# A change to a kernel

A Trainium2 kernel in raw Bass. Each change is traced through the code before it is run; then its result is given, and at the end why.

## The inputs

From the reference program:

~~~python
kernel_name = 'mk_xattn_ffn_d1_seqx_r2_7a18c0'
~~~

The reference program's inputs, by name, type and shape:

~~~text
x: float32 [16, 512, 512]
ctx_1024: float32 [16, 77, 512]
mask_Bx1xSxS2_ik0: int32 [16, 1, 512, 77]
L0_xattn_w_q: float32 [512, 512]
L0_xattn_b_q: float32 [512]
L0_xattn_w_k: float32 [512, 512]
L0_xattn_b_k: float32 [512]
L0_xattn_w_v: float32 [512, 512]
L0_xattn_b_v: float32 [512]
L0_xattn_w_out: float32 [512, 512]
L0_xattn_b_out: float32 [512]
L0_ffn_ln_gamma: float32 [512]
L0_ffn_ln_beta: float32 [512]
L0_ffn_fc1_q: int32 [512, 2048]
L0_ffn_fc1_scales: float32 [4, 2048]
L0_ffn_fc1_bias: float32 [2048]
L0_ffn_fc2_q: int32 [2048, 512]
L0_ffn_fc2_scales: float32 [16, 512]
L0_ffn_fc2_bias: float32 [512]
~~~

## The kernel

This version passes the check below. Parts that the changes do not touch are left out, as marked.

~~~python
from contextlib import ExitStack
import concourse.bass as bass
from concourse import mybir
F32 = mybir.dt.float32
F32R = mybir.dt.float32r
I32 = mybir.dt.int32
ALU = mybir.AluOpType
ACT = mybir.ActivationFunctionType
AX = mybir.AxisListType
P = 128
HI, LO = 0, 1
PASSES = ((HI, HI), (HI, LO), (LO, HI))
BATCH, SEQ, DM = 16, 512, 512
KEYS = 77
HEADS, DK = 16, 32
FF = 2048
EPS = 1e-5
ZERO_POINT = 128.0
SCALE = float(DK) ** -0.5
MASKED = -1.0e30
TT = SEQ // P
KT = DM // P
HG = P // DK
GK = HG * KEYS
NF = FF // P
CUTS = (0, 103, 206, GK)
CTX = BATCH * KEYS
CHUNK_B = 4
CHUNK = CHUNK_B * KEYS
LAST = BATCH - 1
LOADS = 4
def value_pieces():
    out = []
    for t in range(3):
        for j in range(HG):
            a, b = max(CUTS[t], j * KEYS), min(CUTS[t + 1], (j + 1) * KEYS)
            if a < b:
                out.append((t, a - CUTS[t], a - j * KEYS, b - a, j))
    return out
def wait(eng, sem, value):
    if isinstance(value, int) and value <= 0:
        return
    eng.wait_ge(sem, value)
def by_parity(b, par):
    return b - par if par else b
def one(ap, b):
    return ap[b:b + 1] if isinstance(b, int) else ap[bass.ds(b, 1)]
def keys_and_values(nc, outer, ctxT, wT, b_k, b_v, k_dram, v_dram, w_q, w_o, k_diag, v_diag):
    ROWS = [(r, min(P, CTX - r)) for r in range(0, CTX, P)]
    NR = len(ROWS)
    NC = BATCH // CHUNK_B
    with ExitStack() as ctx:
        def sb(name, shape, dt=F32):
            return ctx.enter_context(nc.sbuf_tensor(name, shape, dt))
        def sem(name):
            return ctx.enter_context(nc.semaphore(name))
# ... lines 57 to 66 left out
        bank = [ctx.enter_context(nc.psum_tensor(f"kv_bank{i}", [P, 512], F32)) for i in range(4)]
# ... lines 68 to 80 left out
        NK = NC * KT
        @block.sync
        def _(sp):
            def load_w(i):
                sp.dma_start(raw[i % 2][:, :, :], wT[i].rearrange("(k p) n -> p k n", p=P)).then_inc(w_in[i], 16)
            def load_ctx(c):
                sp.dma_start(ctx_raw[c % 2][:, :, :],
                             ctxT.rearrange("(k p) n -> p k n", p=P)[:, :, c * CHUNK:(c + 1) * CHUNK]
                             ).then_inc(c_in[c], 16)
            load_w(0)
            load_ctx(0)
            sp.dma_start(bk[:, :], b_k).then_inc(bias_in, 16)
            sp.dma_start(bv[:, :], b_v.partition_broadcast(P)).then_inc(bias_in, 16)
            load_ctx(1)
            load_w(1)
            for c in range(2, NC):
                sp.wait_ge(c_lo, c - 1)
                load_ctx(c)
            for i in range(2, 4):
                sp.wait_ge(w_lo, i - 1)
                load_w(i)
            for n in range(NK):
                c, g = n // KT, n % KT
                sp.wait_ge(k_lo, n + 1)
                for part in (HI, LO):
                    sp.dma_start(
                        k_dram[c * CHUNK_B:(c + 1) * CHUNK_B, :, part, g, :].rearrange("b p k -> p b k").bitcast(F32),
                        k_out[n % 2][:, part, :].rearrange("p (b k) -> p b k", k=KEYS).bitcast(F32),
                    ).then_inc(k_kept[n % 2], 16)
            for r, (row, rows) in enumerate(ROWS):
                sp.wait_ge(v_lo, r + 1)
                sp.dma_start(v_dram[row:row + rows, :].bitcast(F32),
                             v_out[r % 2][0:rows, :, :].rearrange("p t n -> p (t n)").bitcast(F32)
                             ).then_inc(v_kept[r % 2], 16)
            for i in range(2):
                sp.wait_ge(k_kept[i], 32 * (NK // 2))
                sp.wait_ge(v_kept[i], 16 * (NR // 2))
        @block.gpsimd
        def _(pool):
            nc.gpsimd.memset(k_diag[:, :, :, :].bitcast(F32), 0.0)
            nc.gpsimd.memset(v_diag[:, :, :, :, :].bitcast(F32), 0.0)
        @block.scalar
        def _(act):
            def hi_w(i):
                act.wait_ge(w_in[i], 16)
                nc.scalar.activation(split_to[i][:, HI, :, :], raw[i % 2][:, :, :], ACT.Copy,
                                     scale=factor[i]).then_inc(w_hi, 1)
            def hi_ctx(c):
                act.wait_ge(c_in[c], 16)
                nc.scalar.activation(ctx_s[:, HI, :, c * CHUNK:(c + 1) * CHUNK], ctx_raw[c % 2][:, :, :],
                                     ACT.Copy).then_inc(c_hi, 1)
            hi_w(0)
            hi_ctx(0)
            hi_ctx(1)
            hi_w(1)
            for c in range(2, NC):
                hi_ctx(c)
            act.wait_ge(bias_in, 32)
            for n in range(NK):
                c, g = n // KT, n % KT
                act.wait_ge(full, n + 1)
                if n >= 2:
                    act.wait_ge(k_kept[n % 2], 32 * (n // 2))
                nc.scalar.activation(k_out[n % 2][:, HI, :], bank[n % 4][:, 0:CHUNK], ACT.Identity,
                                     bias=bk[:, g:g + 1]).then_inc(k_hi, 1)
                if n in (4, 8):
                    hi_w(1 + n // 4)
            for r, (row, rows) in enumerate(ROWS):
                act.wait_ge(v_sum, r + 1)
                if r >= 2:
                    act.wait_ge(v_kept[r % 2], 16 * (r // 2))
                nc.scalar.activation(v_out[r % 2][0:rows, HI, :], v32[r % 2][0:rows, :], ACT.Copy).then_inc(v_hi, 1)
        @block.vector
        def _(dve):
            def lo_w(i):
                dve.wait_ge(w_hi, i + 1)
                nc.vector.scalar_tensor_tensor(
                    out=split_to[i][:, LO, :, :], in0=raw[i % 2][:, :, :], scalar=factor[i],
                    in1=split_to[i][:, HI, :, :].bitcast(F32), op0=ALU.mult, op1=ALU.subtract).then_inc(w_lo, 1)
            def lo_ctx(c):
                dve.wait_ge(c_hi, c + 1)
                cols = slice(c * CHUNK, (c + 1) * CHUNK)
                nc.vector.tensor_tensor(ctx_s[:, LO, :, cols], ctx_raw[c % 2][:, :, :],
                                        ctx_s[:, HI, :, cols].bitcast(F32), ALU.subtract).then_inc(c_lo, 1)
            lo_w(0)
            lo_ctx(0)
            lo_ctx(1)
            lo_w(1)
            for c in range(2, NC):
                lo_ctx(c)
            for n in range(NK):
                g = n % KT
                dve.wait_ge(k_hi, n + 1)
                nc.vector.scalar_tensor_tensor(
                    out=k_out[n % 2][:, LO, :], in0=bank[n % 4][:, 0:CHUNK], scalar=bk[:, g:g + 1],
                    in1=k_out[n % 2][:, HI, :].bitcast(F32), op0=ALU.add, op1=ALU.subtract).then_inc(k_lo, 1)
                if n in (4, 8):
                    lo_w(1 + n // 4)
            def lo_v(r):
                rows = ROWS[r][1]
                dve.wait_ge(v_hi, r + 1)
                nc.vector.tensor_tensor(v_out[r % 2][0:rows, LO, :], v32[r % 2][0:rows, :],
                                        v_out[r % 2][0:rows, HI, :].bitcast(F32), ALU.subtract).then_inc(v_lo, 1)
            for r, (row, rows) in enumerate(ROWS):
                dve.wait_ge(full, NK + r + 1)
                wait(dve, v_lo, r - 1)
                nc.vector.tensor_tensor(v32[r % 2][0:rows, :], bank[(NK + r) % 4][0:rows, :], bv[0:rows, :],
                                        ALU.add).then_inc(v_sum, 1)
                if r:
                    lo_v(r - 1)
            lo_v(NR - 1)
        @block.tensor
        def _(pe):
            for n in range(NK):
                c, g = n // KT, n % KT
                if n == 0:
                    pe.wait_ge(w_lo, 1)
                if g == 0:
                    pe.wait_ge(c_lo, c + 1)
                if n >= 4:
                    pe.wait_ge(k_lo, n - 3)
                for i, (s, m) in enumerate(PASSES):
                    for k in range(KT):
                        mm = nc.tensor.matmul(bank[n % 4][:, 0:CHUNK], w_k[:, s, k, g * P:(g + 1) * P],
                                              ctx_s[:, m, k, c * CHUNK:(c + 1) * CHUNK],
                                              start=(i == 0 and k == 0), stop=(i == 2 and k == KT - 1))
                mm.then_inc(full, 1)
            pe.wait_ge(w_lo, 2)
            for r, (row, rows) in enumerate(ROWS):
                if r < 4:
                    pe.wait_ge(k_lo, NK - 3 + r)
                else:
                    pe.wait_ge(v_sum, r - 3)
                for i, (s, m) in enumerate(PASSES):
                    for k in range(KT):
                        mm = nc.tensor.matmul(bank[(NK + r) % 4][0:rows, :], ctx_s[:, s, k, row:row + rows],
                                              w_v[:, m, k, :],
                                              start=(i == 0 and k == 0), stop=(i == 2 and k == KT - 1))
                mm.then_inc(full, 1)
def attention_order():
    work = [(f"Q{g}", 0) for g in range(KT)]
    tile = [(f"A{k}", b) for b in range(2) for k in range(KT)]
    for b in range(BATCH):
# ... lines 224 to 226 left out
        tile += [(f"T{g}{t}", b) for g in range(KT) for t in range(3)] + [(f"A{k}", b + 2) for k in range(KT)]
    work += [("O3", LAST - 1), ("V3", LAST)] + [(f"O{t}", LAST) for t in range(TT)]
    orders = {}
    for ring in (work, tile):
        orders.update({x: n for n, x in enumerate(x for x in ring if 0 <= x[1] < BATCH)})
    return orders
ORDER = attention_order()
PER_SEQ = {"Q": 12, "V": 12, "O": 12, "A": 16, "T": 16}
# ... lines 235 to 239 left out
def bank_of(what, b):
    return ORDER[(what, b if isinstance(b, int) else BATCH // 2)] % 2
def attention(nc, x, mask, b_q, b_o, ident_dram, k_dram, v_dram, x2_dram, w_q, w_o, k_diag, v_diag):
    with ExitStack() as ctx:
        def sb(name, shape, dt=F32):
            return ctx.enter_context(nc.sbuf_tensor(name, shape, dt))
        def sem(name):
            return ctx.enter_context(nc.semaphore(name))
# ... lines 248 to 271 left out
        score = ctx.enter_context(nc.psum_tensor("score", [P, TT, 512], F32))
        work = [ctx.enter_context(nc.psum_tensor(f"work{i}", [P, 512], F32)) for i in range(2)]
        tbank = [ctx.enter_context(nc.psum_tensor(f"tbank{i}", [P, 512], F32)) for i in range(2)]
# ... lines 275 to 288 left out
        def run(eng, start, body, end):
            start()
            body(0, 0)
            body(1, 1)
            with eng.Fori(1, BATCH // 2 - 1) as pair:
                body(pair * 2, 0)
                body(pair * 2 + 1, 1)
            body(BATCH - 2, 0)
            body(LAST, 1)
            end()
        def exists(b):
            return not isinstance(b, int) or 0 <= b < BATCH
        @block.sync
        def _(sp):
            def load_x(b):
                if exists(b):
                    if not (isinstance(b, int) and b == 0):
                        sp.wait_ge(t_full, ordinal("A3", b - 1) + 1)
                    sp.dma_start(x_sb[:, :, :], one(x, b).rearrange("o (t p) n -> (o p) t n", p=P)).then_inc(x_in, 16)
# ... lines 308 to 321 left out
            def load_v(b, par):
                if exists(b):
                    if not (isinstance(b, int) and b < 2):
                        sp.wait_ge(work_full, ordinal("V3", b - 2) + 1)
                    seqs = v_dram.rearrange("(b k) (m d) -> b k m d", k=KEYS, d=P)
# ... lines 327 to 342 left out
            def start():
                load_x(0)
                sp.dma_start(ident[:, :], ident_dram).then_inc(const_in, 16)
                sp.dma_start(bq_in[:, :], b_q).then_inc(const_in, 16)
                sp.dma_start(bo[:, :], b_o.partition_broadcast(P)).then_inc(const_in, 16)
                load_mask(0, 0)
                load_k(0, 0)
                load_x(1)
                load_k(1, 1)
                load_mask(1, 1)
                load_v(0, 0)
            def body(b, par):
                load_res(b - 1, 0)
                load_x(b + 2)
                load_res(b - 1, 1)
                load_res(b - 1, 2)
                load_k(b + 2, par)
                store_x2(b - 2, 3)
                load_v(b + 1, 1 - par)
                load_res(b - 1, 3)
                load_mask(b + 2, par)
                for t in range(3):
                    store_x2(b - 1, t)
            def end():
                store_x2(LAST - 1, 3)
                for t in range(TT):
                    load_res(LAST, t)
                for t in range(TT):
                    store_x2(LAST, t)
                for t in range(TT):
                    sp.wait_ge(x2_out[t], 16 * BATCH)
            run(sp, start, body, end)
        @block.gpsimd
        def _(pool):
            def finish_ln(b):
                if exists(b):
                    pool.wait_ge(var_done, b * 2 + 2)
                    wait(pool, xn_done, b * TT)
                    nc.gpsimd.tensor_tensor(rstd[:, :], var_eps[:, :], minus_half[:, :], ALU.pow).then_inc(rstd_done, 1)
                    pool.wait_ge(rstd_done, b + 1)
                    nc.gpsimd.tensor_tensor(shift[:, :], neg_mean[:, :], rstd[:, :], ALU.mult).then_inc(ln_done, 1)
# ... lines 384 to 393 left out
            def start():
                nc.gpsimd.memset(minus_half[:, :], -0.5).then_inc(half_set, 1)
                pool.wait_ge(half_set, 1)
                finish_ln(0)
                finish_ln(1)
                norm(0, 0)
                pool.wait_ge(const_in, 48)
            def body(b, par):
                norm(b, 1)
                add_bo(b - 1, 0)
                norm(b, 2)
                add_bo(b - 1, 1)
                norm(b, 3)
                finish_ln(b + 2)
                add_bo(b - 1, 2)
                norm(b + 1, 0)
                add_bo(b - 1, 3)
            def end():
                for t in range(TT):
                    add_bo(LAST, t)
            run(pool, start, body, end)
        @block.scalar
        def _(act):
            def make_xn(b, tiles):
                if exists(b):
                    act.wait_ge(ln_done, b + 1)
                    for t in tiles:
                        nc.scalar.activation(x_sb[:, t, :], x_sb[:, t, :], ACT.Identity,
                                             scale=rstd[:, t:t + 1], bias=shift[:, t:t + 1]).then_inc(xn_done, 1)
            def x_his(b, k):
                if exists(b):
                    act.wait_ge(t_full, ordinal(f"A{k}", b) + 1)
                    if k == 0 and exists(b - 1):
                        act.wait_ge(work_full, ordinal("Q3", b - 1) + 1)
                    nc.scalar.activation(xT[:, HI, k, :], tbank[bank_of(f"A{k}", b)][:, :],
# ... lines 429 to 445 left out
            def exps(b, g, t):
                if exists(b):
                    if t == 0:
                        act.wait_ge(peaked, b * KT + (g + 1))
                    for j in range(HG):
                        tile = prob[:, g, t, j * KEYS:(j + 1) * KEYS]
                        ins = nc.scalar.activation(tile, tile, ACT.Exp, scale=1.0,
                                                   bias=neg_peak[:, g, t * HG + j:t * HG + j + 1])
                    if t == TT - 1:
                        ins.then_inc(exp_done, 1)
            def a_his(b, par, g):
                if exists(b):
                    act.wait_ge(work_full, ordinal(f"V{g}", b) + 1)
                    if g == 0 and exists(b - 2):
                        act.wait_ge(work_full, ordinal("O3", b - 2) + 1)
                    nc.scalar.activation(aT[:, par, HI, g, :], work[bank_of(f"V{g}", b)][:, :],
                                         ACT.Copy).then_inc(a_hi, 1)
            def start():
                make_xn(0, range(TT))
                for k in range(KT):
                    x_his(0, k)
                act.wait_ge(bq_done, 1)
                for g in range(KT):
                    q_his(0, g)
                make_xn(1, range(TT))
                for t in range(TT):
                    exps(0, 0, t)
                for k in range(KT):
                    x_his(1, k)
                for t in range(TT):
                    exps(0, 1, t)
            def body(b, par):
                for g in range(KT):
                    eb, eg = (b, g + 2) if g < 2 else (b + 1, g - 2)
                    t_his(b, g, 0)
                    t_his(b, g, 1)
                    exps(eb, eg, 0)
                    exps(eb, eg, 1)
                    t_his(b, g, 2)
                    exps(eb, eg, 2)
                    q_his(b + 1, g)
                    if g == 2:
                        make_xn(b + 2, (0, 1))
                    exps(eb, eg, 3)
                    if g == 2:
                        make_xn(b + 2, (2, 3))
                    if g == 3:
                        for k in range(KT):
                            x_his(b + 2, k)
                    if g == 0:
                        a_his(b - 1, 1 - par, 3)
                    else:
                        a_his(b, par, g - 1)
            def end():
                a_his(LAST, 1, 3)
            run(act, start, body, end)
        @block.vector
        def _(dve):
            def token_stats(b, tiles):
                if exists(b):
                    if tiles[0] == 0:
                        dve.wait_ge(x_in, b * 16 + 16)
                        wait(dve, ln_done, b)
                    for t in tiles:
                        nc.vector.bn_stats(stats[:, t, :], x_sb[:, t, :]).then_inc(ln_own, 1)
# ... lines 511 to 540 left out
            def a_los(b, par, g):
                if exists(b):
                    dve.wait_ge(a_hi, b * KT + (g + 1))
                    nc.vector.tensor_tensor(aT[:, par, LO, g, :], work[bank_of(f"V{g}", b)][:, :],
                                            aT[:, par, HI, g, :].bitcast(F32), ALU.subtract).then_inc(work_free, 1)
# ... lines 546 to 557 left out
            def by_head(g):
                return prob[:, g, :, :].rearrange("p t (h k) -> p (t h) k", k=KEYS)
# ... lines 560 to 576 left out
            def start():
                nc.vector.memset(carrier[:, 0:1], 0.0)
                token_stats(0, range(TT))
                layernorm(0)
                dve.wait_ge(const_in, 48)
                nc.vector.tensor_scalar(bq[:, :], bq_in[:, :], SCALE, None, ALU.mult).then_inc(bq_done, 1)
                make_bias(0, 0)
                for k in range(KT):
                    x_los(0, k)
                dve.wait_ge(bq_done, 1)
                q_los(0, 0)
                q_los(0, 1)
                mask_scores(0, 0, 0)
                q_los(0, 2)
                peaks(0, 0)
                mask_scores(0, 0, 1)
                q_los(0, 3)
                token_stats(1, range(TT))
                layernorm(1)
                peaks(0, 1)
                mask_scores(0, 0, 2)
                peaks(0, 2)
                for k in range(KT):
                    x_los(1, k)
                totals(0, 0)
                totals(0, 1)
            def body(b, par):
                for g in range(KT):
                    t_los(b, g, 0)
                    t_los(b, g, 1)
                    if g == 0:
                        mask_scores(b, par, 3)
                    else:
                        mask_scores(b + 1, 1 - par, g - 1)
                    t_los(b, g, 2)
                    if g == 0:
                        peaks(b, 3)
                    else:
                        peaks(b + 1, g - 1)
                    q_los(b + 1, g)
                    if g == 3:
                        x_los(b + 2, 0)
                        x_los(b + 2, 1)
                    if g == 0:
                        project(b - 2, 3)
                        make_bias(b + 1, 1 - par)
                        token_stats(b + 2, (0, 1))
                        totals(b, 2)
                        a_los(b - 1, 1 - par, 3)
                    else:
                        project(b - 1, g - 1)
                        if g == 1:
                            token_stats(b + 2, (2, 3))
                            totals(b, 3)
                            layernorm(b + 2)
                        else:
                            totals(b + 1, g - 2)
                        if g == 3:
                            x_los(b + 2, 2)
                            x_los(b + 2, 3)
                        a_los(b, par, g - 1)
            def end():
                project(LAST - 1, 3)
                a_los(LAST, 1, 3)
                for t in range(TT):
                    project(LAST, t)
            run(dve, start, body, end)
        @block.tensor
        def _(pe):
# ... lines 646 to 660 left out
            def queries(b, g):
                if exists(b):
# ... lines 663 to 665 left out
                    for i, (s, m) in enumerate(PASSES):
                        for k in range(KT):
                            mm = nc.tensor.matmul(to[:, :], w_q[:, s, k, g * P:(g + 1) * P], xT[:, m, k, :],
                                                  start=(i == 0 and k == 0), stop=(i == 2 and k == KT - 1))
                    mm.then_inc(work_full, 1)
            def scores(b, par, g):
# ... lines 672 to 689 left out
            def weigh_values(b, par, g):
                if exists(b):
# ... lines 692 to 695 left out
                    for t in range(3):
                        n = CUTS[t + 1] - CUTS[t]
                        for i, (s, m) in enumerate(PASSES):
                            mm = nc.tensor.matmul(to[:, :], v_diag[0:n, par, t, s * KT + g, :],
                                                  pT[0:n, g % 2, m, t, :],
                                                  start=(t == 0 and i == 0), stop=(t == 2 and i == 2))
                    mm.then_inc(work_full, 1)
            def project(b, par, t):
                if exists(b):
                    to = free_bank(f"O{t}", b)
                    if t == 0:
                        pe.wait_ge(work_free, ordinal("V3", b) + 1)
                    for i, (s, m) in enumerate(PASSES):
                        for g in range(KT):
                            mm = nc.tensor.matmul(to[:, :], aT[:, par, s, g, t * P:(t + 1) * P], w_o[:, m, g, :],
                                                  start=(i == 0 and g == 0), stop=(i == 2 and g == KT - 1))
                    mm.then_inc(work_full, 1)
            def start():
                pe.wait_ge(const_in, 48)
                for k in range(KT):
                    transpose_x(0, k)
                queries(0, 0)
                queries(0, 1)
                scores(0, 0, 0)
                queries(0, 2)
                scores(0, 0, 1)
                queries(0, 3)
                scores(0, 0, 2)
                for k in range(KT):
                    transpose_x(1, k)
            def body(b, par):
                for g in range(KT):
                    transpose_p(b, g, 0)
                    transpose_p(b, g, 1)
                    if g == 0:
                        scores(b, par, 3)
                    else:
                        scores(b + 1, 1 - par, g - 1)
                    transpose_p(b, g, 2)
                    queries(b + 1, g)
                    if g == 0:
                        project(b - 2, par, 3)
                        weigh_values(b - 1, 1 - par, 3)
                    else:
                        if g == 3:
                            transpose_x(b + 2, 0)
                            transpose_x(b + 2, 1)
                        project(b - 1, 1 - par, g - 1)
                        if g == 3:
                            transpose_x(b + 2, 2)
                            transpose_x(b + 2, 3)
                        weigh_values(b, par, g - 1)
            def end():
                project(LAST - 1, 0, 3)
                weigh_values(LAST, 1, 3)
                for t in range(TT):
                    project(LAST, 1, t)
            run(pe, start, body, end)
def feed_forward(nc, x2_dram, out, ident_dram, gamma, beta, q1, s1, b1, q2, s2, b2):
    with ExitStack() as ctx:
        def sb(name, shape, dt=F32):
            return ctx.enter_context(nc.sbuf_tensor(name, shape, dt))
        def sem(name):
            return ctx.enter_context(nc.semaphore(name))
        ident = sb("ident3", [P, P])
        w1_at = nc.sbuf_base
        w1 = sb("w1", [P, KT, FF], F32R)
        w1_codes = nc.alloc_sbuf_tensor_at("w1_codes", [P, KT, FF], I32, offset=w1_at)
        w2_at = nc.sbuf_base
        w2 = sb("w2", [P, 2, NF, DM], F32R)
        w2_codes = nc.alloc_sbuf_tensor_at("w2_codes", [P, 2, NF, DM], I32, offset=w2_at)
        w2_f = nc.alloc_sbuf_tensor_at("w2_f", [P, 2, NF, DM], F32, offset=w2_at)
        hT = [sb(f"hT{i}", [P, 2, KT, SEQ], F32R) for i in range(2)]
        gam, bet = sb("gamma_col", [P, KT]), sb("beta_col", [P, KT])
        s1_col = sb("s1_col", [P, KT, NF])
        b1_col = sb("b1_col", [P, NF])
        b2_half = sb("b2_half", [P, DM])
        x2 = sb("x2", [P, 2, TT, DM])
        h = sb("h", [P, TT, DM])
        h_f = sb("h_f", [P, 2, SEQ])
        stats, mv = sb("stats3", [P, TT, 6]), sb("mv3", [P, TT, 2])
        var_eps, rstds = sb("var_eps3", [P, 2, TT]), sb("rstds", [P, 2, TT])
        neg_mean, minus_half = sb("neg_mean3", [P, TT]), sb("minus_half3", [P, 2, TT])
        carrier = sb("carrier3", [P, 2])
        h_scale, h_shift = rstds[:, 1, :], sb("h_shift", [P, TT])
        u_scale, u_shift = sb("u_scale", [P, TT]), sb("u_shift", [P, TT])
        y = sb("y", [P, 2, SEQ])
        th = sb("th", [P, 2, SEQ])
        a = sb("a", [P, 2, 2, SEQ], F32R)
        acc = ctx.enter_context(nc.psum_tensor("acc", [P, TT, 512], F32))
        g_bank = [ctx.enter_context(nc.psum_tensor(f"g_bank{k}", [P, 512], F32)) for k in range(KT)]
        const_in, b2_done = sem("const_in3"), sem("b2_done")
        w_in = [sem(f"w_in3_{i}") for i in range(LOADS)]
        w1_done, q_f, w_f, w2_hi, w2_lo = (sem(n) for n in ("w1_done", "q_f", "w_f", "w2_hi", "w2_lo"))
        x2_in = [sem(f"x2_in{i}") for i in range(2)]
        out_kept = [sem(f"out_kept{i}") for i in range(2)]
        half_set, own, var_done, rstd_done, ln_done = (
            sem(n) for n in ("half_set3", "ln_own3", "var_done3", "rstd_done3", "ln_done3"))
        h_done, r_done, res_done = sem("h_done"), sem("r_done"), sem("res_done")
        h_full, h_scaled, h_hi, h_lo = sem("h_full"), sem("h_scaled"), sem("h_hi"), sem("h_lo")
        g_full, y_begun, added, th_done, a_done, a_hi, a_lo = (
            sem(n) for n in ("g_full", "y_begun", "added", "th_done", "a_done", "a_hi3", "a_lo3"))
        f2_done, acc_full, out_ready = sem("f2_done"), sem("acc_full"), sem("out_ready")
        block = ctx.enter_context(nc.Block())
        AHEAD = 2
        ADDS = KT - 1
        NEXT_STATS = {2: (0, 1), 3: (2, 3)}
        NEXT_ROWS = {4: (0, 1), 5: (2, 3)}
        NEXT_RES = {6: (0, 1), 7: (2, 3)}
        NEXT_H = {8: 0, 9: 1, 11: 2, 13: 3}
        def run(eng, start, body, end):
            start()
            body(0, 0)
            body(1, 1)
            with eng.Fori(1, BATCH // 2 - 1) as pair:
                body(pair * 2, 0)
                body(pair * 2 + 1, 1)
            body(BATCH - 2, 0)
            body(LAST, 1)
            end()
        def exists(b):
            return not isinstance(b, int) or 0 <= b < BATCH
        def first(b):
            return isinstance(b, int) and b == 0
        def back(b, f, steps):
            return (b, f - steps) if f >= steps else (b - 1, f - steps + NF)
        @block.sync
        def _(sp):
            def load_x2(b, par):
                if exists(b):
                    if exists(b - 2):
                        sp.wait_ge(out_kept[par], by_parity(b, par) * (8 * TT))
                    sp.dma_start(x2[:, par, :, :], one(x2_dram, b).rearrange("o (t p) n -> (o p) t n", p=P)
                                 ).then_inc(x2_in[par], 16)
            def store(b, par):
                if exists(b):
                    for t in range(TT):
                        sp.wait_ge(out_ready, b * TT + (t + 1))
                        sp.dma_start(one(out, b)[:, t * P:(t + 1) * P, :].rearrange("o p n -> (o p) n"),
                                     x2[:, par, t, :]).then_inc(out_kept[par], 16)
            def load_w(f):
                if f >= LOADS:
                    sp.wait_ge(w2_lo, f - LOADS + 1)
                cols = slice(f * P, (f + 1) * P)
                sp.dma_start(w1_codes[:, :, cols], q1.rearrange("(k p) n -> p k n", p=P)[:, :, cols]
                             ).then_inc(w_in[f % LOADS], 16)
                sp.dma_start(w2_codes[:, LO, f, :], q2[cols, :]).then_inc(w_in[f % LOADS], 16)
                sp.dma_start(w2_f[:, HI, f, :], s2[f, :].partition_broadcast(P)).then_inc(w_in[f % LOADS], 16)
            def start():
                load_x2(0, 0)
                load_w(0)
                for to, of in ((ident, ident_dram), (gam, gamma), (bet, beta), (b1_col, b1)):
                    sp.dma_start(to[:, :], of).then_inc(const_in, 16)
                sp.dma_start(s1_col[:, :, :], s1).then_inc(const_in, 16)
                load_w(1)
                sp.dma_start(b2_half[:, :], b2.partition_broadcast(P)).then_inc(const_in, 16)
                load_w(2)
                load_x2(1, 1)
                for f in range(3, NF):
                    load_w(f)
            def body(b, par):
                if not first(b):
                    store(b - 1, 1 - par)
                    load_x2(b + 1, 1 - par)
            def end():
                store(LAST, 1)
                for i in range(2):
                    sp.wait_ge(out_kept[i], 8 * TT * BATCH)
            run(sp, start, body, end)
        @block.gpsimd
        def _(pool):
            def residual(b, par):
                if exists(b):
                    for t in range(TT):
                        pool.wait_ge(r_done, b * TT + (t + 1))
                        nc.gpsimd.tensor_tensor(x2[:, par, t, :], x2[:, par, t, :], b2_half[:, :],
                                                ALU.add).then_inc(res_done, 1)
            def finish_ln(b):
                if exists(b):
                    pool.wait_ge(var_done, b * 3 + 3)
                    wait(pool, r_done, b * TT)
                    nc.gpsimd.tensor_tensor(rstds[:, :, :], var_eps[:, :, :], minus_half[:, :, :],
                                            ALU.pow).then_inc(rstd_done, 1)
                    pool.wait_ge(rstd_done, b + 1)
                    nc.gpsimd.tensor_tensor(h_shift[:, :], neg_mean[:, :], h_scale, ALU.mult).then_inc(ln_done, 1)
                    nc.gpsimd.tensor_tensor(u_shift[:, :], neg_mean[:, :], rstds[:, 0, :], ALU.mult).then_inc(ln_done, 1)
                    nc.gpsimd.tensor_scalar(u_scale[:, :], rstds[:, 0, :], 1.0, None, ALU.add).then_inc(ln_done, 1)
            def dequantise(f):
                cols = slice(f * P, (f + 1) * P)
                pool.wait_ge(w_in[f % LOADS], 48 * (f // LOADS + 1))
                nc.gpsimd.tensor_scalar(w1[:, :, cols], w1_codes[:, :, cols], -ZERO_POINT, None,
                                        ALU.add).then_inc(w1_done, 1)
                w = w2_f[:, LO, f, :]
                nc.gpsimd.tensor_scalar(w, w2_codes[:, LO, f, :], -ZERO_POINT, None, ALU.add).then_inc(q_f, 1)
                pool.wait_ge(q_f, f + 1)
                nc.gpsimd.tensor_tensor(w, w, w2_f[:, HI, f, :], ALU.mult).then_inc(w_f, 1)
            def h_los(b, par):
                if exists(b):
                    for k in range(KT):
                        pool.wait_ge(h_hi, b * KT + (k + 1))
                        nc.gpsimd.tensor_tensor(hT[par][:, LO, k, :], h_f[:, k % 2, :],
                                                hT[par][:, HI, k, :].bitcast(F32), ALU.subtract).then_inc(h_lo, 1)
            def start():
                nc.gpsimd.memset(minus_half[:, :, :], -0.5).then_inc(half_set, 1)
                pool.wait_ge(half_set, 1)
                finish_ln(0)
                dequantise(0)
                h_los(0, 0)
                dequantise(1)
                pool.wait_ge(b2_done, 1)
            def body(b, par):
                if first(b):
                    for f in range(AHEAD, 2 * AHEAD):
                        dequantise(f)
                    residual(0, 0)
                    for f in range(2 * AHEAD, NF):
                        dequantise(f)
                        if f == 8:
                            finish_ln(1)
                else:
                    finish_ln(b + 1)
                residual(b + 1, 1 - par)
                h_los(b + 1, 1 - par)
            run(pool, start, body, lambda: None)
        @block.scalar
        def _(act):
            def make_h(b, par, tiles):
                if exists(b):
                    if tiles[0] == 0:
                        act.wait_ge(ln_done, b * 3 + 3)
                        if exists(b - 1):
                            act.wait_ge(h_full, b * KT)
                    for t in tiles:
                        nc.scalar.activation(h[:, t, :], x2[:, par, t, :], ACT.Identity,
                                             scale=rstds[:, 1, t:t + 1], bias=h_shift[:, t:t + 1]).then_inc(h_done, 1)
            def make_r(b, par, tiles):
                if exists(b):
                    for t in tiles:
                        act.wait_ge(h_done, b * TT + (t + 1))
                        nc.scalar.activation(x2[:, par, t, :], x2[:, par, t, :], ACT.Identity,
                                             scale=u_scale[:, t:t + 1], bias=u_shift[:, t:t + 1]).then_inc(r_done, 1)
            def h_his(b, par, k):
                if exists(b):
                    act.wait_ge(h_full, b * KT + (k + 1))
                    wait(act, h_lo, b * KT + (k - 1))
                    nc.scalar.activation(h_f[:, k % 2, :], g_bank[k][:, :], ACT.Identity,
                                         scale=gam[:, k:k + 1], bias=bet[:, k:k + 1]).then_inc(h_scaled, 1)
                    act.wait_ge(h_scaled, b * KT + (k + 1))
                    if k == 0 and exists(b - 2):
                        act.wait_ge(g_full, (b - 1) * (NF * KT))
                    nc.scalar.activation(hT[par][:, HI, k, :], h_f[:, k % 2, :], ACT.Copy).then_inc(h_hi, 1)
            def split_w(f):
                act.wait_ge(w_f, f + 1)
                nc.scalar.activation(w2[:, HI, f, :], w2_f[:, LO, f, :], ACT.Copy,
                                     scale=0.25).then_inc(w2_hi, 1)
            def begin(b, f):
                n = b * NF + f
                act.wait_ge(g_full, n * KT + 1)
                wait(act, a_lo, n - 1)
                nc.scalar.activation(y[:, f % 2, :], g_bank[0][:, :], ACT.Identity, scale=s1_col[:, 0, f:f + 1],
                                     bias=b1_col[:, f:f + 1]).then_inc(y_begun, 1)
            def tanh(b, f):
                n = b * NF + f
                act.wait_ge(added, (n + 1) * ADDS)
                nc.scalar.activation(th[:, f % 2, :], y[:, f % 2, :], ACT.Tanh, scale=0.5).then_inc(th_done, 1)
            def a_his(b, f):
                if exists(b):
                    n = b * NF + f
                    act.wait_ge(a_done, n + 1)
                    wait(act, f2_done, n - 1)
                    nc.scalar.activation(a[:, f % 2, HI, :], y[:, f % 2, :], ACT.Copy).then_inc(a_hi, 1)
            def start():
                act.wait_ge(const_in, 96)
                make_h(0, 0, range(TT))
                split_w(0)
                for k in range(KT):
                    h_his(0, 0, k)
                split_w(1)
                make_r(0, 0, range(TT))
            def body(b, par):
                for f in range(NF):
                    if f - 1 in NEXT_H:
                        h_his(b + 1, 1 - par, NEXT_H[f - 1])
                    begin(b, f)
                    a_his(*back(b, f, 1))
                    if first(b) and f + AHEAD < NF:
                        split_w(f + AHEAD)
                    if f in NEXT_ROWS:
                        make_h(b + 1, 1 - par, NEXT_ROWS[f])
                    if f in NEXT_RES:
                        make_r(b + 1, 1 - par, NEXT_RES[f])
                    tanh(b, f)
            def end():
                a_his(LAST, NF - 1)
            run(act, start, body, end)
        @block.vector
        def _(dve):
            def token_stats(b, par, tiles):
                if exists(b):
                    if tiles[0] == 0:
                        dve.wait_ge(x2_in[par], by_parity(b, par) * 8 + 16)
                        wait(dve, ln_done, b * 3)
                    for t in tiles:
                        nc.vector.bn_stats(stats[:, t, :], x2[:, par, t, :]).then_inc(own, 1)
            def layernorms(b):
                if exists(b):
                    dve.wait_ge(own, b * 8 + 4)
                    nc.vector.tensor_copy(carrier[:, 1:2], carrier[:, 0:1])
                    for t in range(TT):
                        nc.vector.bn_aggr(mv[:, t, :], stats[:, t, :]).then_inc(own, 1)
                    mean, var = mv[:, :, 0], mv[:, :, 1]
                    dve.wait_ge(own, b * 8 + 8)
                    nc.vector.tensor_scalar(var_eps[:, 0, :], var, EPS, None, ALU.add).then_inc(var_done, 1)
                    nc.vector.tensor_scalar(var_eps[:, 1, :], var, 1.0 + EPS, EPS * EPS,
                                            ALU.mult, ALU.add).then_inc(var_done, 1)
                    nc.vector.tensor_scalar(neg_mean[:, :], mean, -1.0, None, ALU.mult).then_inc(var_done, 1)
            def split_w(f):
                dve.wait_ge(w2_hi, f + 1)
                nc.vector.scalar_tensor_tensor(out=w2[:, LO, f, :], in0=w2_f[:, LO, f, :], scalar=0.25,
                                               in1=w2[:, HI, f, :].bitcast(F32),
                                               op0=ALU.mult, op1=ALU.subtract).then_inc(w2_lo, 1)
            def add_group(b, f, k):
                n = b * NF + f
                dve.wait_ge(g_full, n * KT + (k + 1))
                if k == 1:
                    dve.wait_ge(y_begun, n + 1)
                else:
                    dve.wait_ge(added, n * ADDS + (k - 1))
                nc.vector.scalar_tensor_tensor(out=y[:, f % 2, :], in0=g_bank[k][:, :], scalar=s1_col[:, k, f:f + 1],
                                               in1=y[:, f % 2, :], op0=ALU.mult, op1=ALU.add).then_inc(added, 1)
            def activate(b, f):
                if exists(b):
                    dve.wait_ge(th_done, b * NF + (f + 1))
                    nc.vector.scalar_tensor_tensor(out=y[:, f % 2, :], in0=th[:, f % 2, :], scalar=1.0,
                                                   in1=y[:, f % 2, :], op0=ALU.add, op1=ALU.mult).then_inc(a_done, 1)
            def a_los(b, f):
                if exists(b):
                    dve.wait_ge(a_hi, b * NF + (f + 1))
                    nc.vector.tensor_tensor(a[:, f % 2, LO, :], y[:, f % 2, :], a[:, f % 2, HI, :].bitcast(F32),
                                            ALU.subtract).then_inc(a_lo, 1)
            def outputs(b, par, tiles):
                if exists(b):
                    for t in tiles:
                        if t < TT - 1:
                            dve.wait_ge(acc_full, b * (TT - 1) + (t + 1))
                        else:
                            dve.wait_ge(f2_done, b * NF + NF)
                        dve.wait_ge(res_done, b * TT + (t + 1))
                        nc.vector.tensor_tensor(x2[:, par, t, :], acc[:, t, :], x2[:, par, t, :],
                                                ALU.add).then_inc(out_ready, 1)
            def start():
                nc.vector.memset(carrier[:, 0:1], 0.0)
                dve.wait_ge(const_in, 96)
                token_stats(0, 0, range(TT))
                layernorms(0)
                nc.vector.tensor_scalar(b2_half[:, :], b2_half[:, :], 0.5, None, ALU.mult).then_inc(b2_done, 1)
                split_w(0)
                split_w(1)
            def body(b, par):
                for f in range(NF):
                    activate(*back(b, f, 1))
                    if f == 2:
                        outputs(b - 1, 1 - par, (0, 1))
                    add_group(b, f, 1)
                    a_los(*back(b, f, 1))
                    if f == 2:
                        outputs(b - 1, 1 - par, (2, 3))
                    add_group(b, f, 2)
                    if first(b) and f + AHEAD < NF:
                        split_w(f + AHEAD)
                    add_group(b, f, 3)
                    if f in NEXT_STATS:
                        token_stats(b + 1, 1 - par, NEXT_STATS[f])
                    if f == max(NEXT_STATS):
                        layernorms(b + 1)
            def end():
                activate(LAST, NF - 1)
                a_los(LAST, NF - 1)
                outputs(LAST, 1, range(TT))
            run(dve, start, body, end)
        @block.tensor
        def _(pe):
            def transpose_h(b, k):
                if exists(b):
                    if k == 0:
                        pe.wait_ge(h_done, b * TT + TT)
                    for t in range(TT):
                        mm = nc.tensor.transpose(g_bank[k][:, t * P:(t + 1) * P], h[:, t, k * P:(k + 1) * P],
                                                 ident[:, :])
                    mm.then_inc(h_full, 1)
            def group_used(b, f, k):
                if k == 0:
                    wait(pe, y_begun, b * NF + (f + 1))
                else:
                    wait(pe, added, (b * NF + f) * ADDS + k)
            def fc1(b, par, f):
                if f == 0:
                    pe.wait_ge(h_lo, b * KT + KT)
                if first(b):
                    pe.wait_ge(w1_done, f + 1)
                for k in range(KT):
                    group_used(*back(b, f, 1), k)
                    if f and NEXT_H.get(f - 1) == k and exists(b + 1):
                        pe.wait_ge(h_scaled, (b + 1) * KT + (k + 1))
                    for part in (HI, LO):
                        mm = nc.tensor.matmul(g_bank[k][:, :], w1[:, k, f * P:(f + 1) * P], hT[par][:, part, k, :],
                                              start=(part == HI), stop=(part == LO))
                    mm.then_inc(g_full, 1)
            def fc2(b, f):
                if not exists(b):
                    return
                n = b * NF + f
                pe.wait_ge(a_lo, n + 1)
                if first(b):
                    pe.wait_ge(w2_lo, f + 1)
                for t in range(TT):
                    if f == 0 and exists(b - 1):
                        pe.wait_ge(out_ready, b * TT + (t - 3))
                    for i, (s, m) in enumerate(PASSES):
                        mm = nc.tensor.matmul(acc[:, t, :], a[:, f % 2, s, t * P:(t + 1) * P], w2[:, m, f, :],
                                              start=(f == 0 and i == 0), stop=(f == NF - 1 and i == 2))
                    if f == NF - 1 and t < TT - 1:
                        mm.then_inc(acc_full, 1)
                mm.then_inc(f2_done, 1)
            def start():
                pe.wait_ge(const_in, 96)
                for k in range(KT):
                    transpose_h(0, k)
            def body(b, par):
                for f in range(NF):
                    fc1(b, par, f)
                    fc2(*back(b, f, 2))
                    if f in NEXT_H and exists(b + 1):
                        group_used(b, f, NEXT_H[f])
                        transpose_h(b + 1, NEXT_H[f])
            def end():
                fc2(LAST, NF - 2)
                fc2(LAST, NF - 1)
            run(pe, start, body, end)
def xattn_ffn(nc, x, ctxT, mask, wqT, b_q, wkT, b_k, wvT, b_v, woT, b_o, ident, gamma, beta, q1, s1, b1, q2, s2, b2,
              out):
    k_dram = nc.dram_tensor("k_kept_dram", (BATCH, P, 2, KT, KEYS), F32R, kind="Internal").ap()
    v_dram = nc.dram_tensor("v_kept_dram", (CTX, 2 * DM), F32R, kind="Internal").ap()
    x2_dram = nc.dram_tensor("x2_kept_dram", (BATCH, SEQ, DM), F32, kind="Internal").ap()
    with ExitStack() as ctx:
        w_q = ctx.enter_context(nc.sbuf_tensor("w_q", [P, 2, KT, DM], F32R))
        w_o = ctx.enter_context(nc.sbuf_tensor("w_o", [P, 2, KT, DM], F32R))
        k_diag = ctx.enter_context(nc.sbuf_tensor("k_diag", [P, 2, 2 * KT, GK], F32R))
        v_diag = ctx.enter_context(nc.sbuf_tensor("v_diag", [P, 2, 3, 2 * KT, P], F32R))
        keys_and_values(nc, ctx, ctxT, (wkT, wvT, wqT, woT), b_k, b_v, k_dram, v_dram, w_q, w_o, k_diag, v_diag)
        attention(nc, x, mask, b_q, b_o, ident, k_dram, v_dram, x2_dram, w_q, w_o, k_diag, v_diag)
    feed_forward(nc, x2_dram, out, ident, gamma, beta, q1, s1, b1, q2, s2, b2)
def kernel(x, ctx_1024, mask_Bx1xSxS2_ik0, L0_xattn_w_q, L0_xattn_b_q, L0_xattn_w_k, L0_xattn_b_k, L0_xattn_w_v,
           L0_xattn_b_v, L0_xattn_w_out, L0_xattn_b_out, L0_ffn_ln_gamma, L0_ffn_ln_beta, L0_ffn_fc1_q,
           L0_ffn_fc1_scales, L0_ffn_fc1_bias, L0_ffn_fc2_q, L0_ffn_fc2_scales, L0_ffn_fc2_bias):
    import numpy as np
    import concourse.bacc as bacc
    from concourse.bass_utils import run_bass_kernel_spmd
    def column(v):
        return np.asarray(v).reshape(-1, P).T
    arrays = {
        "x": x,
        "ctxT": np.asarray(ctx_1024).reshape(CTX, DM).T,
        "mask": np.asarray(mask_Bx1xSxS2_ik0).reshape(BATCH, SEQ, KEYS),
        "wqT": np.asarray(L0_xattn_w_q).T,
        "b_q": column(L0_xattn_b_q),
        "wkT": np.asarray(L0_xattn_w_k).T,
        "b_k": column(L0_xattn_b_k),
        "wvT": np.asarray(L0_xattn_w_v).T,
        "b_v": L0_xattn_b_v,
        "woT": np.asarray(L0_xattn_w_out).T,
        "b_o": L0_xattn_b_out,
        "identity": np.eye(P, dtype=np.float32),
        "gamma": column(L0_ffn_ln_gamma),
        "beta": column(L0_ffn_ln_beta),
        "fc1_q": L0_ffn_fc1_q,
        "fc1_scales": np.asarray(L0_ffn_fc1_scales).reshape(KT, NF, P).transpose(2, 0, 1),
        "fc1_bias": column(L0_ffn_fc1_bias),
        "fc2_q": L0_ffn_fc2_q,
        "fc2_scales": L0_ffn_fc2_scales,
        "fc2_bias": L0_ffn_fc2_bias,
    }
    nc = bacc.Bacc("TRN2", target_bir_lowering=False, num_devices=1)
    given, args = {}, []
    for name, a in arrays.items():
        a = np.ascontiguousarray(a)
        given[f"in_{name}"] = a
        args.append(nc.dram_tensor(f"in_{name}", a.shape, mybir.dt.from_np(a.dtype), kind="ExternalInput").ap())
    out = nc.dram_tensor("out_x", (BATCH, SEQ, DM), F32, kind="ExternalOutput").ap()
    xattn_ffn(nc, *args, out)
    return run_bass_kernel_spmd(nc, [given], core_ids=[0]).results[0]["out_x"]
~~~

## The check

Each version is built for the chip and then run in the instruction-level simulator with its race detector on. The run must end, and the outputs must be finite and agree with the reference within bounds. A version can fail by a data race, a semaphore race, a deadlock, NaN or inf, wrong values, a read of memory that it has not written, or a refusal by the build. The simulator fills memory that was never written with NaN and refuses most reads of bytes that still belong to an earlier tile.

## Change 1, to the kernel above

~~~diff
--- before.py
+++ after.py
@@ -799,10 +799,11 @@
         block = ctx.enter_context(nc.Block())
         AHEAD = 2
         ADDS = KT - 1
-        NEXT_STATS = {2: (0, 1), 3: (2, 3)}
-        NEXT_ROWS = {4: (0, 1), 5: (2, 3)}
-        NEXT_RES = {6: (0, 1), 7: (2, 3)}
-        NEXT_H = {8: 0, 9: 1, 11: 2, 13: 3}
+        NEXT_STATS = {4: 0, 5: 1, 6: 2, 7: 3}
+        NEXT_ROWS = {8: (0, 1), 9: (2, 3)}
+        NEXT_H = {10: 0, 11: 1, 12: 2, 13: 3}
+        NEXT_RES = {12: (0, 1), 13: (2, 3)}
+        H_EARLY = (0, 1)
         def run(eng, start, body, end):
             start()
             body(0, 0)
@@ -914,8 +915,8 @@
                             finish_ln(1)
                 else:
                     finish_ln(b + 1)
+                h_los(b + 1, 1 - par)
                 residual(b + 1, 1 - par)
-                h_los(b + 1, 1 - par)
             run(pool, start, body, lambda: None)
         @block.scalar
         def _(act):
@@ -955,9 +956,9 @@
                 nc.scalar.activation(y[:, f % 2, :], g_bank[0][:, :], ACT.Identity, scale=s1_col[:, 0, f:f + 1],
                                      bias=b1_col[:, f:f + 1]).then_inc(y_begun, 1)
             def tanh(b, f):
-                n = b * NF + f
-                act.wait_ge(added, (n + 1) * ADDS)
-                nc.scalar.activation(th[:, f % 2, :], y[:, f % 2, :], ACT.Tanh, scale=0.5).then_inc(th_done, 1)
+                if exists(b):
+                    act.wait_ge(added, (b * NF + (f + 1)) * ADDS)
+                    nc.scalar.activation(th[:, f % 2, :], y[:, f % 2, :], ACT.Tanh, scale=0.5).then_inc(th_done, 1)
             def a_his(b, f):
                 if exists(b):
                     n = b * NF + f
@@ -974,18 +975,21 @@
                 make_r(0, 0, range(TT))
             def body(b, par):
                 for f in range(NF):
-                    if f - 1 in NEXT_H:
+                    if f - 1 in NEXT_H and NEXT_H[f - 1] not in H_EARLY:
                         h_his(b + 1, 1 - par, NEXT_H[f - 1])
                     begin(b, f)
+                    tanh(*back(b, f, 1))
                     a_his(*back(b, f, 1))
+                    if f in NEXT_H and NEXT_H[f] in H_EARLY:
+                        h_his(b + 1, 1 - par, NEXT_H[f])
                     if first(b) and f + AHEAD < NF:
                         split_w(f + AHEAD)
                     if f in NEXT_ROWS:
                         make_h(b + 1, 1 - par, NEXT_ROWS[f])
                     if f in NEXT_RES:
                         make_r(b + 1, 1 - par, NEXT_RES[f])
-                    tanh(b, f)
             def end():
+                tanh(LAST, NF - 1)
                 a_his(LAST, NF - 1)
             run(act, start, body, end)
         @block.vector
@@ -1053,19 +1057,23 @@
                 split_w(1)
             def body(b, par):
                 for f in range(NF):
+                    if f == 2:
+                        outputs(b - 1, 1 - par, (2,))
+                    add_group(b, f, 1)
+                    if f == 2:
+                        outputs(b - 1, 1 - par, (3,))
                     activate(*back(b, f, 1))
-                    if f == 2:
-                        outputs(b - 1, 1 - par, (0, 1))
-                    add_group(b, f, 1)
+                    add_group(b, f, 2)
+                    if f == 1:
+                        outputs(b - 1, 1 - par, (0,))
                     a_los(*back(b, f, 1))
-                    if f == 2:
-                        outputs(b - 1, 1 - par, (2, 3))
-                    add_group(b, f, 2)
+                    if f == 1:
+                        outputs(b - 1, 1 - par, (1,))
                     if first(b) and f + AHEAD < NF:
                         split_w(f + AHEAD)
                     add_group(b, f, 3)
                     if f in NEXT_STATS:
-                        token_stats(b + 1, 1 - par, NEXT_STATS[f])
+                        token_stats(b + 1, 1 - par, (NEXT_STATS[f],))
                     if f == max(NEXT_STATS):
                         layernorms(b + 1)
             def end():
@@ -1117,6 +1125,10 @@
                     if f == NF - 1 and t < TT - 1:
                         mm.then_inc(acc_full, 1)
                 mm.then_inc(f2_done, 1)
+            def next_h(b, f):
+                if exists(b + 1):
+                    group_used(b, f, NEXT_H[f])
+                    transpose_h(b + 1, NEXT_H[f])
             def start():
                 pe.wait_ge(const_in, 96)
                 for k in range(KT):
@@ -1124,10 +1136,11 @@
             def body(b, par):
                 for f in range(NF):
                     fc1(b, par, f)
+                    if f in NEXT_H and NEXT_H[f] in H_EARLY:
+                        next_h(b, f)
                     fc2(*back(b, f, 2))
-                    if f in NEXT_H and exists(b + 1):
-                        group_used(b, f, NEXT_H[f])
-                        transpose_h(b + 1, NEXT_H[f])
+                    if f in NEXT_H and NEXT_H[f] not in H_EARLY:
+                        next_h(b, f)
             def end():
                 fc2(LAST, NF - 2)
                 fc2(LAST, NF - 1)
~~~

### Trace

1. The diff, in order. All hunks lie in `feed_forward`.
 - Tables: `NEXT_STATS` {4:0, 5:1, 6:2, 7:3}, `NEXT_ROWS` {8, 9}, `NEXT_H` {10:0, 11:1, 12:2, 13:3}, `NEXT_RES` {12, 13}, new `H_EARLY`. They time bn_stats on `x2`, `make_h`, the transposes into `g_bank[k]`, and `make_r`.
 - Pool body: `h_los` now precedes `residual` (`hT`, `h_lo`; `x2`, `res_done`).
 - ACT `tanh`: guarded by `exists(b)`, same count rewritten (`added`, `th`, `th_done`).
 - ACT body and end: `tanh` runs one block later, after `begin`; `h_his` for k=0,1 moves to the same f; `tanh(LAST, NF-1)` is added.
 - DVE body: `add_group` 1 precedes `activate`, `add_group` 2 precedes `a_los`, `outputs` is split over f=1 and f=2, stats take one tile per f, `layernorms` follows f=7.
 - PE: `next_h` helper; k=0,1 transposes come before `fc2`, k=2,3 after.

2. Table shapes and stats counts. `token_stats(b + 1, 1 - par, (NEXT_STATS[f],))` wraps the integer, so `tiles[0]` works. Tile 0 comes at f=4 and takes the `x2_in` and `ln_done` waits. Four increments of `own` plus four from bn_aggr still make 8 per sequence, so for b+1=1 the waits `own` 12 and 16 fit. The counts agree.

3. Delayed tanh, buffer `th`. Could `tanh(n)` overwrite `th[n%2]` before `activate(n-2)` read it? ACT issues `a_his(n-2)` earlier, and that waits `a_done >= n-1`, which completes only with `activate(n-2)`. For n=5: `a_done >= 4`. This closes.

4. Buffer `y`. `begin(b, f)` overwrites `y[f%2]` after `wait(act, a_lo, n - 1)`, so `a_los(n-2)` is finished. `add_group(n,1)` waits `y_begun` n+1; groups 2 and 3 wait the preceding `added`. `activate(n-1)` waits `th_done >= n`, and that tanh waited `added >= 3n`. No access is unordered.

5. Does the steady rotation lock? Take n=5 within one sequence. ACT: begin(5) needs `g_full >= 21` and `a_lo >= 4`, that is `a_los(3)`, issued in DVE block 4. DVE block 4 needs `th_done` 4 and `a_hi` 4, both issued in ACT block 4 after begin(4). PE `fc1(5)` needs the adds of block 4, then `fc2(3)` needs `a_lo >= 4`. Every dependency points to an earlier block or an earlier instruction of the same block. The rotation runs, apart from the weight loading of the first sequence.

6. First body, weight loading. At b=0 the pool code is unchanged here:
 `for f in range(2 * AHEAD, NF): dequantise(f)` / `if f == 8: finish_ln(1)`.
 Pool runs dequantise 2, 3, residual(0), dequantise 4, 5, 6, 7, 8, then `finish_ln(1)`. After dequantise(8), `w_f` = 9.
 `finish_ln(1)` starts with `pool.wait_ge(var_done, b * 3 + 3)` = 6. `layernorms(0)` supplies 3; the other 3 come only from `layernorms(1)`.

7. Where is `layernorms(1)` now? `if f == max(NEXT_STATS)` holds at f=7 instead of f=3. DVE block 7 at b=0 reads: add_group(7,1), activate(6), add_group(7,2), a_los(6), `split_w(f + AHEAD)` = split_w(9), add_group(7,3), token_stats tile 3, layernorms(1).
 Can DVE pass split_w(9)? It opens with `dve.wait_ge(w2_hi, f + 1)` = 10. `w2_hi` is incremented only by ACT `split_w`, once each for 0, 1, 2, ..., so the tenth is ACT split_w(9), issued in ACT block 7. That one waits `act.wait_ge(w_f, f + 1)` = 10.
 `w_f` rises only at the end of `dequantise`, so 10 needs dequantise(9). Pool issues dequantise(9) after `finish_ln(1)`.

8. The chain is closed: Pool at `var_done >= 6` (value 3) waits for DVE `layernorms(1)`; DVE at `w2_hi >= 10` (value 9) waits for ACT split_w(9); ACT at `w_f >= 10` (value 9) waits for Pool dequantise(9). Each engine works through its own list in order, and no other instruction raises these semaphores. In the old tables `layernorms(1)` followed split_w(5) at f=3, which needs only dequantise(5), issued well before `finish_ln(1)`.

9. Can the DMA side break the circle? `load_w(9)` waits `w2_lo >= 6`, reached by DVE split_w(5) at block 3. The codes arrive, but Pool is not there to use them. The hang stays.

10. Does something fail before block 7? Blocks 0 to 6 need DVE split_w up to 8, thus dequantise(8), which Pool completes before its wait. `residual(0,0)` waits `r_done` 4 from `make_r(0,...)` in the ACT start, which needs `ln_done` and `h_done` only. `outputs(-1)`, `tanh(-1,15)`, `a_his(-1,15)` are skipped by `exists`. In block 4, bn_stats of `x2[:,1]` waits `x2_in[1] >= 16`, from `load_x2(1, 1)` in start. `by_parity(1,1)*8+16` is 16. No earlier fault appears.

11. Remaining places, briefly. PE `next_h(b,10)` waits `y_begun >= n+1` before transposing into `g_bank[0]`; `fc1(b,11)` for k=0 waits `h_scaled`, since `NEXT_H.get(10) == 0`. ACT h_his(k=0) at f=10 follows begin(10), so that pair is satisfiable. k=1 needs `added` from add_group(11,1), which DVE issues without waiting for it. k=2 and k=3 run on ACT at f=13 and f=14, before begin, after PE has issued their transposes behind `fc2` of 10 and 11.

12. Pool reorder: h_his(k=2) needs `h_lo` one past the old total, which the first `h_los` step supplies; `residual` then waits `r_done` from f=12, 13. Its consumer, `outputs(b+1)`, comes a whole sequence later. Sound.

13. `outputs` split: at f=1, tile 0 waits `acc_full` from `fc2(b-1,15)`, issued by PE in block 1 behind `fc1(b,1)` and `a_lo` of (b-1,15), the latter done in DVE block 0. Tiles 2 and 3 follow at f=2, and `fc2(b,0)` waits `out_ready` per tile. No circle.

14. Weighing. The only fault found is the three-way wait of steps 6 to 8, in the first sequence at f=7, and it holds on every schedule because all counts are fixed. The attention phase is untouched and left-out helpers play no part in it. The forecast is a run that never ends: Pool, DVE and ACT stand still in the first feed-forward body, with PE and sync behind them.

Verdict before the run: it deadlocks (chance of passing: 3 in 100).

### Result

The version deadlocked.

~~~text
DeadlockException: Deadlock detected!
simulate(): machine quiescent with 11 timeline(s) still parked — deadlock:
  Core 0: ACT waits for PL, PL waits for DVE, DVE waits for ACT.
  The program has branches, so an instruction said to be still to come may never run.
  Core 0: ACT is stuck at I-5684 (Activation, kernel.py:950): w_f (Sem171) is 9 and must be >= 10. PL I-5394 (TensorTensor, kernel.py:892) would add 1, but comes 7 instructions after I-5384, where PL is stuck; 6 more instructions would add to it.
  Core 0: PL is stuck at I-5384 (EventSemaphore, just before kernel.py:878): var_done3 (Sem180) is 3 and must be >= 6. DVE I-7052 (TensorScalarPtr, kernel.py:1012) would add 1, but comes 9 instructions after I-7040, where DVE is stuck; 14 more instructions would add to it.
  Core 0: DVE is stuck at I-7040 (TensorScalarPtr, kernel.py:1018): w2_hi (Sem172) is 9 and must be >= 10. ACT I-5684 (Activation, kernel.py:950) would add 1, but ACT is stuck at it; 6 more instructions would add to it.
  Core 0: PE is stuck at I-9160 (Matmult, kernel.py:1109): added (Sem192) is 23 and must be >= 24. DVE I-7043 (TensorScalarPtr, kernel.py:1028) would add 1, but comes 2 instructions after I-7040, where DVE is stuck
~~~

## Trying a fix

Steps 6 to 8 found it. ACT `w_f` 9 of 10 is split_w(9), PL `var_done3` 3 of 6 is `finish_ln(1)`, and DVE `w2_hi` 9 of 10 stops before `layernorms(1)`. Moving `layernorms(1)` to block 7 demands dequantise(9) first, so the Pool call must follow f == 9.

~~~diff
--- before.py
+++ after.py
@@ -912,5 +912,5 @@
                     for f in range(2 * AHEAD, NF):
                         dequantise(f)
-                        if f == 8:
+                        if f == max(NEXT_STATS) + AHEAD:
                             finish_ln(1)
                 else:
~~~

With the call after dequantise(9), `w_f` reaches 10, both split_w(9) run, and `layernorms(1)` raises `var_done` to 6. The later split_w(10) on ACT waits only for Pool to return from `finish_ln(1)`, which needs nothing from block 8. No count or buffer changes. The remaining risk is a fault after block 7 that the hang hid; recounting `h_lo`, `h_scaled` and `out_ready` through the next sequence finds no circle. Chance of passing: 90 in 100.

The patched version passed the check.

The run confirms that `finish_ln(1)` after `dequantise(9)` ends the circle. It shows nothing of a chip, where the patched version was not run. The patch cures the fault, keeps the whole change and places that call one item later. "waits only for Pool to return from `finish_ln(1)`" is too narrow: `split_w(10)` also needs `dequantise(10)`, which waits for `w_in[2]`. "must follow f == 9" holds while `layernorms(1)` stands behind `split_w(9)`: by the printed code, running the stats of tile 3 and `layernorms(1)` ahead of `split_w(9)` in DVE block 7 would break this circle too (not run).

## Why change 1 failed

Each engine passes its waits in program order, so a wait in one list must not stand before work on which its own producer depends; the code and the message both show this. Before the change, `f == 8` lay three `dequantise` items behind what `layernorms(1)` required. A chip would hang as well (not run); the Trainium skill's page on debugging hangs lists unsatisfiable semaphore waits as a cause.

The trace in hindsight. The verdict was right, by the real cause; steps 6 to 8 decided it and hold. Step 10 says too little with "`ln_done` and `h_done` only": in the ACT start `make_r` also stands behind `h_his` (`h_full`, `h_lo`) and `split_w(1)` (`w_f` 2), all of which can be met, so its conclusion holds. The message also shows PE at `added` 23, which fits DVE having issued `add_group(7,1)` and `add_group(7,2)` but not the third. The patched version keeps the delayed tanh, the split `outputs`, the new `NEXT_H` order and the Pool reorder, so its pass bears out the conclusions of steps 3 to 5 and 11 to 13 in the simulator. No step on the fault rested on left-out lines.

To carry over. When a change moves a producer later on one engine, recount, wherever other work is interleaved (here the weight work of the first sequence), which item each engine has reached at its next wait, and check every hard-coded position such as `if f == 8` against the moved tables.
